# A change to a kernel

A Trainium2 kernel in Tile. Each change is traced through the code before it is run; then its result is given, and at the end why.

## The inputs

From the reference program:

~~~python
kernel_name = 'mk_seq_preln_d2_jaxref_r8_d271b7'
~~~

The reference program's inputs, by name, type and shape:

~~~text
L0_attn_u: float32 [8, 512, 128]
L0_attn_W_in: float32 [128, 128]
L0_attn_W_out: float32 [128, 128]
L0_attn_Wp: float32 [384, 128]
L0_attn_bp: float32 [384]
L0_attn_alpha_log: float32 [128]
L0_attn_delta_bias: float32 [128]
L0_attn_log_gamma: float32 []
L0_ffn_W: float32 [8, 128, 128]
L0_ffn_b: float32 [8, 128]
L0_ffn_logits: float32 [8]
L0_ffn_u: float32 [8]
L1_attn_ln_g: float32 [128]
L1_attn_ln_b: float32 [128]
L1_attn_w_qkvb: float32 [128, 512]
L1_attn_b_qkvb: float32 [512]
L1_attn_w_out: float32 [128, 128]
L1_attn_b_out: float32 [128]
L1_ffn_w_router: float32 [128, 8]
L1_ffn_w1: float32 [8, 128, 512]
L1_ffn_b1: float32 [8, 512]
L1_ffn_w2: float32 [8, 512, 128]
L1_ffn_b2: float32 [8, 128]
~~~

## The kernel

This version passes the check below. Parts that the changes do not touch are left out, as marked.

~~~python
from collections import deque
from contextlib import ExitStack, contextmanager
import concourse.bass as bass
import concourse.tile as tile
from concourse import mybir
from concourse.masks import make_identity
from concourse._compat import with_exitstack
F32 = mybir.dt.float32
U32 = mybir.dt.uint32
I32 = mybir.dt.int32
AF = mybir.ActivationFunctionType
ALU = mybir.AluOpType
AX = mybir.AxisListType
P = 128
NH = 16
DH = 8
TC = 64
QT = TC // 4
BL = 4
NR = 2 * DH
NE = 8
NHB = 4
SQUARINGS = 24
GROUPS = (2, 2, 2, 1, 1)
TINY = 1e-30
LN_EPS = 1e-5
NORM_EPS = 1e-6
EPS_A = 1e-4
EPS = 1e-12
# ... lines 30 to 57 left out
):
    nc = tc.nc
    B, T, D = u.shape
    NT = TC // QT
    NG = T // TC
    N = B * TC
    NB = N // BL
    QN = B * QT
    QB = QT // BL
    CH = [i for i, n in enumerate(GROUPS) for _ in range(n)]
    assert len(CH) == NG
    MAXT = max(GROUPS) * NT
    def blocks_of(n):
        return (2 * n * N - NE) // P + NE
    MAXB = blocks_of(max(GROUPS))
    const = ctx.enter_context(tc.tile_pool(name="const", bufs=1))
    pipe = ctx.enter_context(tc.tile_pool(name="pipe", bufs=1))
    small = ctx.enter_context(tc.tile_pool(name="small", bufs=2))
    scanp = ctx.enter_context(tc.tile_pool(name="scan", bufs=3))
    dram = ctx.enter_context(tc.tile_pool(name="dram", bufs=2, space=bass.MemoryType.DRAM))
    tables = ctx.enter_context(tc.tile_pool(name="tables", bufs=1, space=bass.MemoryType.DRAM))
    kept_p = ctx.enter_context(tc.tile_pool(name="kept_p", bufs=6, space=bass.MemoryType.DRAM))
    ps_mm = ctx.enter_context(tc.tile_pool(name="ps_mm", bufs=2, space=bass.MemoryType.PSUM))
    ps_st = ctx.enter_context(tc.tile_pool(name="ps_st", bufs=1, space=bass.MemoryType.PSUM))
    ps_h = ctx.enter_context(tc.tile_pool(name="ps_h", bufs=2, space=bass.MemoryType.PSUM))
    ps_o = ctx.enter_context(tc.tile_pool(name="ps_o", bufs=2, space=bass.MemoryType.PSUM))
    def ctile(shape, name, dtype=F32):
        return const.tile(shape, dtype, tag=name, name=name)
    def ptile(shape, tag, bufs=1, dtype=F32):
        return pipe.tile(shape, dtype, tag=tag, name=tag, bufs=bufs)
    def stile(shape, tag, dtype=F32):
        return small.tile(shape, dtype, tag=tag, name=tag)
    def gtile(shape, tag, dtype=F32):
        return small.tile(shape, dtype, tag=tag, name=tag, bufs=1)
    def mm_tile():
        return ps_mm.tile([P, N], F32, tag="mm", name="mm")
    def ph_tile():
        return ps_h.tile([P, N], F32, tag="ph", name="ph")
    def po_tile():
        return ps_o.tile([P, N], F32, tag="po", name="po")
    def of_sequence(tile_, g, dram_):
        for b in range(B):
            yield (
                tile_[b * QT : (b + 1) * QT],
                dram_[b, g * TC : (g + 1) * TC, :].rearrange("(q t) d -> t q d", t=QT),
            )
    def load_x(g):
        x = ptile([P, NT, D], "x")
        for dst, src in of_sequence(x, g, u):
            nc.sync.dma_start(dst, src)
        return x
    w_both = ptile([P, 2, P], "hid", 3)
    nc.sync.dma_start(w_both[:, 0, :], W_in)
    nc.sync.dma_start(w_both[:, 1, :], W_out)
    first_x = load_x(0)
    wp_raw = ptile([P, 3, D], "hid", 3)
    nc.sync.dma_start(wp_raw, Wp.rearrange("(c p) d -> p c d", p=P))
    R_BP, R_AL, R_DB, R_G, R_B, R_QKVB, R_B1 = 0, 3, 4, 5, 6, 7, 11
    n_rows = R_B1 + NE * NHB
    rows = ptile([n_rows, P], "hid", 3)
# ... lines 118 to 122 left out
    lg_col = ctile([P, 1], "lg_col")
# ... lines 124 to 127 left out
    wqkvb = ctile([P, 4 * P], "wqkvb")
# ... lines 129 to 141 left out
    ident = ctile([P, P], "ident")
    make_identity(nc, ident)
    ones = ctile([P, P], "ones")
# ... lines 145 to 149 left out
    head_ones = ctile([P, P], "head_ones")
    nc.gpsimd.memset(head_ones, 1.0)
    for base_, step in ((0, 1), (DH - 1, -1)):
# ... lines 153 to 189 left out
    st = [ps_st.tile([P, N], F32, tag=f"st{i}", name=f"st{i}") for i in range(2)]
    NS = DH * B * (BL + 1)
    def terms(n):
        return st[n % 2][:, 0:NS].rearrange("p (jb s) -> p jb s", s=BL + 1)
    def w_of(n):
        return st[n % 2][:, NS : NS + B * BL].rearrange("p (b t) -> p b t", t=BL)
# ... lines 196 to 211 left out
    wT = ctile([P, 5, P], "wT")
# ... lines 213 to 222 left out
    nc.vector.tensor_copy(cols, pr[:, P : P + n_rows])
    def col(r):
        return cols[:, r : r + 1]
    FW = NHB * P + NHB
    w1b_dram = tables.tile([NE * P, FW], F32, tag="w1b_dram", name="w1b_dram")
# ... lines 228 to 232 left out
    dbias = ctile([P, 1], "dbias")
    nc.vector.tensor_add(dbias, col(R_BP), col(R_DB))
    nbq = ctile([P, 1], "nbq")
    nc.vector.tensor_scalar_mul(nbq, col(R_QKVB), -1.0)
    def softplus(dst, absx, relux):
        nc.scalar.activation(absx, absx, AF.Exp, scale=-1.0)
        nc.scalar.activation(absx, absx, AF.Ln, bias=1.0)
        nc.gpsimd.tensor_add(dst, absx, relux)
# ... lines 241 to 257 left out
    nc.scalar.activation(ex, ex, AF.Ln, scale=-1.0)
# ... lines 259 to 271 left out
    for dst, src, row in (
        (wsel, ffn_W.rearrange("e d f -> (e d) f"), w_row),
        (bsel, ffn_b, b_row),
    ):
# ... lines 276 to 281 left out
    sp = ctile([P, 24], "sp")
    smax, rmax, tr0, rtr, sums, lam, sig = (sp[:, i : i + 2] for i in (0, 2, 4, 6, 8, 12, 14))
    nc.vector.tensor_reduce(smax, w_both, AX.X, ALU.max, apply_absolute_value=True)
    pm = ph_tile()
    nc.tensor.transpose(pm[0:2, 0:P], smax, ident)
    diag = ctile([2, 4], "diag")
    nc.vector.tensor_reduce(diag[:, 0:1], pm[0:2, 0:P], AX.X, ALU.max)
    nc.vector.tensor_scalar(diag[:, 2:4], ident[0:2, 0:2], diag[:, 0:1], None, ALU.mult)
    pm = ph_tile()
    nc.tensor.matmul(pm[:, 0:2], lhsT=ones[0:2, :], rhs=diag[:, 2:4], start=True, stop=True)
    nc.vector.tensor_scalar_max(smax, pm[:, 0:2], TINY)
    nc.vector.reciprocal(rmax, smax)
    a0 = ptile([P, 2, P], "x3T")
    sq_tmp = ptile([P, 2, P], "yb")
    def over_both(v):
        return v.unsqueeze(2).to_broadcast([P, 2, P])
    def trace_of(dst, src, masks):
        nc.vector.tensor_mul(sq_tmp, src, masks)
        part = stile([P, 2], "part")
        nc.vector.tensor_reduce(part, sq_tmp, AX.X, ALU.add)
        pt = ph_tile()
        nc.tensor.matmul(pt[:, 0:2], lhsT=ones, rhs=part, start=True, stop=True)
        nc.vector.tensor_scalar_max(dst, pt[:, 0:2], TINY)
    def squared(src):
        pq = ph_tile()
        for i in range(2):
            nc.tensor.matmul(
                pq[:, i * P : (i + 1) * P], lhsT=src[:, i, :], rhs=src[:, i, :], start=True, stop=True
            )
        return pq[:, 0 : 2 * P].rearrange("p (i k) -> p i k", k=P)
    eye_both = ident.unsqueeze(1).to_broadcast([P, 2, P])
    cur = ptile([P, 2, P], "xbT", 2)
    nc.vector.tensor_mul(cur, w_both, over_both(rmax))
    for step in range(SQUARINGS + 1):
        sq = squared(cur)
        cur = a0 if step == 0 else ptile([P, 2, P], "xbT", 2)
        if step % 3 == 0:
            nc.vector.tensor_copy(cur, sq)
            trace_of(tr0 if step == 0 else rtr, cur, eye_both)
            nc.vector.reciprocal(rtr, tr0 if step == 0 else rtr)
            nc.vector.tensor_mul(cur, cur, over_both(rtr))
        else:
            nc.vector.tensor_copy(cur, sq)
    trace_of(sums, cur, a0)
    trace_of(rtr, cur, eye_both)
    nc.vector.reciprocal(rtr, rtr)
    nc.vector.tensor_mul(lam, sums, rtr)
    nc.vector.tensor_mul(lam, lam, tr0)
    half = ctile([P, 2], "half")
    nc.vector.memset(half, 0.5)
    nc.gpsimd.tensor_tensor(sig, lam, half, ALU.pow)
    nc.gpsimd.tensor_mul(sig, sig, smax)
    nc.gpsimd.tensor_scalar_max(sig, sig, 1.0)
    gain = ctile([P, 1], "gain")
    nc.gpsimd.tensor_mul(gain, sig[:, 0:1], sig[:, 1:2])
    nc.vector.reciprocal(gain, gain)
    nc.scalar.activation(lg_col, lg_col, AF.Exp)
    nc.gpsimd.tensor_mul(gain, gain, lg_col)
    def statistics(src, part):
        st = stile([P, NT, 6], "st" + part)
        mv = stile([P, NT, 2], "mv" + part)
        for i in range(NT):
            nc.vector.bn_stats(st[:, i, :], src[:, i, :])
            nc.vector.bn_aggr(mv[:, i, :], st[:, i, :])
        rstd = stile([P, NT], "rstd" + part)
        nc.gpsimd.tensor_scalar_add(rstd, mv[:, :, 1], LN_EPS)
        nc.gpsimd.tensor_tensor(rstd, rstd, mhalf, ALU.pow)
        return mv, rstd
    def normalised(src, mv, rstd, part, bufs=1):
        shift = stile([P, NT], "shift" + part)
        nc.vector.scalar_tensor_tensor(shift, mv[:, :, 0], -1.0, rstd, ALU.mult, ALU.mult)
        xn = ptile([P, NT, D], "xn" + part, bufs)
        for i in range(NT):
            nc.scalar.activation(
                xn[:, i, :], src[:, i, :], AF.Identity, bias=shift[:, i : i + 1], scale=rstd[:, i : i + 1]
            )
        return xn
    def transposed(xn, psum=mm_tile):
        pt = psum()
        for i in range(NT):
            nc.tensor.transpose(pt[:, i * P : (i + 1) * P], xn[:, i, :], ident)
        return pt
    def project(weights, xT):
        pt = mm_tile()
        nc.tensor.matmul(pt, lhsT=weights, rhs=xT, start=True, stop=True)
        return pt
    def tokens_out(xT, weights, psum=mm_tile):
        pt = psum()
        for i in range(NT):
            nc.tensor.matmul(
                pt[:, i * P : (i + 1) * P], lhsT=xT[:, i * P : (i + 1) * P], rhs=weights, start=True, stop=True
            )
        return pt.rearrange("p (i d) -> p i d", d=D)
    def over_tiles(v):
        return v.unsqueeze(1).to_broadcast([P, NT, D])
    z_prev = None
    def ssm(x):
        nonlocal z_prev
        mv, rstd = statistics(x, "a")
        xT = ptile([P, N], "xT")
        nc.scalar.copy(xT, transposed(normalised(x, mv, rstd, "a")))
        pd = project(wT[:, 0, :], xT)
        t1 = ptile([P, N], "a1")
        t2 = ptile([P, N], "a2")
        nc.vector.tensor_scalar(t2, pd, dbias, 0.0, ALU.add, ALU.max)
        nc.scalar.preload_act_table_set("natural_log_exp_and_others")
        nc.scalar.activation(t1, pd, AF.Abs, bias=dbias)
        softplus(t1, t1, t2)
        nc.scalar.activation(t1, t1, AF.Exp, scale=nalpha)
        nc.vector.tensor_scalar_min(t1, t1, 1.0 - EPS_A)
        tb = ptile([P, N], "a3")
        nc.scalar.activation(tb, project(wT[:, 1, :], xT), AF.Tanh, bias=col(R_BP + 1))
        tcc = ptile([P, N], "a4")
        nc.scalar.activation(tcc, project(wT[:, 2, :], xT), AF.Tanh, bias=col(R_BP + 2))
        a2 = ptile([P, N], "a5")
        nc.scalar.activation(a2, t1, AF.Square)
        r = ptile([P, N], "a6")
        nc.scalar.activation(r, tb, AF.Square)
        p = ptile([P, N], "a7")
        nc.scalar.activation(p, tcc, AF.Square)
        nc.gpsimd.tensor_add(p, p, a2)
        nc.gpsimd.tensor_mul(a2, a2, r)
        d = t2
        nc.vector.tensor_sub(d, p, r)
        nc.vector.tensor_mul(d, d, d)
        nc.vector.scalar_tensor_tensor(d, a2, 4.0, d, ALU.mult, ALU.add)
        nc.scalar.activation(d, d, AF.Ln, bias=eps_col)
        nc.scalar.activation(d, d, AF.Exp, scale=0.5)
        nc.gpsimd.tensor_add(p, p, r)
# ... lines 411 to 414 left out
        nc.scalar.activation(p, p, AF.Exp, scale=-0.5)
        def by_quarter(v):
            return v.rearrange("p (q b t) -> p q b t", b=B, t=QT)
        def steps_of(v):
            return v.rearrange("p b (q t) -> p q b t", t=QT)
# ... lines 420 to 422 left out
        drive = ptile([P, B, TC + 1], "drive")
# ... lines 424 to 428 left out
        else:
            nc.vector.tensor_copy(drive[:, :, 0:1], z_prev[:, :, TC : TC + 1])
# ... lines 431 to 438 left out
        z_prev = z
        nc.gpsimd.tensor_mul(by_quarter(r), by_quarter(tcc), steps_of(z[:, :, 0:TC]))
        x1 = ptile([P, NT, D], "x1")
        nc.vector.scalar_tensor_tensor(x1, tokens_out(r, wT[:, 4, :]), gain, x, ALU.mult, ALU.add)
        return x1
    def linear(x1):
        mv, rstd = statistics(x1, "a")
        xT = ptile([P, N], "xT")
        nc.vector.tensor_copy(xT, transposed(normalised(x1, mv, rstd, "a")))
        x1b = ptile([P, NT, D], "a3")
        nc.gpsimd.tensor_add(x1b, x1, over_tiles(bsel))
        x2 = ptile([P, NT, D], "x2", 2)
        nc.vector.tensor_add(x2, tokens_out(xT, wsel), x1b)
        return x2
    def by_block(v):
        return v.rearrange("p (k t) -> p k t", t=BL)
    def delta_in(g, x2):
        mv, rstd = statistics(x2, "b")
        rstd2 = stile([P, NT], "rstd2")
        nc.gpsimd.tensor_mul(rstd2, rstd, rstd)
        nc.gpsimd.tensor_mul(rstd2, rstd2, mv[:, :, 1])
        nc.gpsimd.tensor_scalar_add(rstd2, rstd2, LN_EPS)
        nc.gpsimd.tensor_tensor(rstd2, rstd2, mhalf, ALU.pow)
        xin = normalised(x2, mv, rstd, "b")
        xh = ptile([P, NT, D], "xh")
        for i in range(NT):
# ... lines 465 to 467 left out
        nc.gpsimd.tensor_add(base, base, over_tiles(bout_bc))
        nT = ptile([P, N], "b1")
        nc.scalar.activation(nT, transposed(xh), AF.Identity, bias=col(R_B), scale=col(R_G))
        kn = ptile([P, N], "kn")
        n2 = ptile([P, N], "b2")
        pk_ = project(wqkvb[:, P : 2 * P], nT)
        nc.scalar.activation(kn, pk_, AF.Identity, bias=col(R_QKVB + 1))
        nc.scalar.activation(n2, pk_, AF.Square, bias=col(R_QKVB + 1))
        pn = project(head_ones, n2)
        nc.vector.tensor_scalar_max(n2, pn, NORM_EPS * NORM_EPS)
        nc.scalar.activation(n2, n2, AF.Ln)
        nc.scalar.activation(n2, n2, AF.Exp, scale=-0.5)
        nc.gpsimd.tensor_mul(kn, kn, n2)
        qn = ptile([P, N], "qn")
        nc.scalar.activation(qn, project(wqkvb[:, 0:P], nT), AF.Identity, bias=nbq, scale=-1.0)
        beta = ptile([P, N], "beta")
        nc.scalar.activation(beta, project(wqkvb[:, 3 * P : 4 * P], nT), AF.Sigmoid, bias=col(R_QKVB + 3))
        vals = ptile([P, N], "vals")
        nc.scalar.activation(
            vals, project(wqkvb[:, 2 * P : 3 * P], nT), AF.Identity, bias=col(R_QKVB + 2)
        )
        scratch = dram.tile([2, NT, P, QN], F32, tag="scratch", name="scratch")
        for x, src in enumerate((qn, kn)):
# ... lines 491 to 494 left out
        pa, pb, pc, pd = (ptile([P, N], t) for t in ("b3", "b4", "b2", "b5"))
        nc.gpsimd.tensor_mul(pa, qn, kn)
        pb, pc, pd = by_block(pb), by_block(pc), by_block(pd)
# ... lines 498 to 504 left out
        planes = qk_planes[g % 2]
        flat = lambda v: v.rearrange("p k t -> p (k t)")
        a1 = ptile([P, NB, 4], "b6")
        an = ptile([P, NB, 4], "b1")
        a2, n2_ = an[:, :, 0:2], an[:, :, 2:4]
        ps = by_block(project(head_ones, flat(pd)))
        nc.scalar.copy(a1, ps)
        ps = by_block(project(head_ones, flat(pc)))
        nc.scalar.copy(a2, ps[:, :, 2:4])
        nc.scalar.copy(by_block(planes[:, 1, :])[:, :, 2:4], ps[:, :, 0:2])
        nc.scalar.mul(tm[:, :, 0 : BL * BL : BL + 1], bb, -1.0)
# ... lines 516 to 525 left out
        nc.gpsimd.tensor_sub(a1[:, :, 3:4], a1[:, :, 3:4], n2_[:, :, 0:1])
        nc.gpsimd.tensor_mul(tm[:, :, 12:13], a1[:, :, 3:4], bb[:, :, 0:1])
        nc.scalar.copy(planes[:, 3, :], project(head_ones, pa))
        ps = by_block(project(head_ones, flat(pb)))
        nc.scalar.copy(by_block(planes[:, 2, :])[:, :, 1:4], ps[:, :, 0:3])
        nc.scalar.copy(by_block(planes[:, 0, :])[:, :, 3:4], ps[:, :, 3:4])
        return scratch, vals, base
# ... lines 533 to 535 left out
    def behind(ins):
        traced = nc.cur_bb.bb.instructions
        last = traced[-1]
        yield
        start = next(k for k in reversed(range(len(traced))) if traced[k] is last) + 1
        for i in traced[start:]:
            tc.add_manual_dep(
                i,
                ins.name,
                mybir.DependencyInfo(mybir.DependencyClass.NoSync, mybir.DependencyReason.DATA),
                reason="behind",
            )
    def quarter_done(ins):
        with behind(ins):
            for _ in range(1 + (len(later) > 4)):
                if later:
                    later.popleft()()
            if soon:
                soon.popleft()()
    def delta_rule(g, scratch, vals, base):
        nonlocal n_block
        tm = t_mats[g % 2].rearrange("p (q b k) s -> p q b k s", q=NT, b=B)
        x3 = ptile([P, NT, D], "x3", 2)
        for q in range(NT):
            cols_q = slice(q * QN, (q + 1) * QN)
            kq = scanp.tile([P, NR * QN], F32, tag="kq", name="kq")
# ... lines 562 to 577 left out
            for k in range(QB):
# ... lines 579 to 586 left out
                prod = scanp.tile([P, B, BL, BL], F32, tag="prod", name="prod", bufs=1)
# ... lines 588 to 618 left out
    def route(g, x3, group):
        mv, rstd = statistics(x3, "e")
        x3n = normalised(x3, mv, rstd, "e", 2)
        x3T = ptile([P, N], "x3T")
        nc.vector.tensor_copy(x3T, transposed(x3n, po_tile))
        pl = po_tile()
        for i in range(NT):
            nc.tensor.matmul(
                pl[:, i * NE : (i + 1) * NE], lhsT=x3T[:, i * P : (i + 1) * P], rhs=wr, start=True, stop=True
            )
        pl = pl[:, 0 : NT * NE].rearrange("p (i e) -> p i e", e=NE)
        def over_experts(v):
            return v.unsqueeze(2).to_broadcast([P, NT, NE])
        stat = stile([P, NT], "stat")
        prob = stile([P, NT, NE], "prob")
        nc.vector.tensor_reduce(stat, pl, AX.X, ALU.max)
        nc.vector.tensor_sub(prob, pl, over_experts(stat))
        nc.scalar.activation(prob, prob, AF.Exp)
        nc.vector.tensor_reduce(stat, prob, AX.X, ALU.add)
        nc.vector.reciprocal(stat, stat)
        nc.vector.tensor_mul(prob, prob, over_experts(stat))
        best = small.tile([P, NT, 8], F32, tag="best", name="best", bufs=6)
        besti = stile([P, NT, 8], "besti", U32)
        bestf = stile([P, NT, 8], "bestf")
        for i in range(NT):
            nc.vector.max(out=best[:, i, :], in_=prob[:, i, :])
            nc.vector.max_index(out=besti[:, i, :], in_max=best[:, i, :], in_values=prob[:, i, :])
        nc.vector.tensor_copy(bestf, besti)
        both = stile([P, NT, NE], "both")
        tiles = slice(len(group["chunks"]) * NT, (len(group["chunks"]) + 1) * NT)
        for c in range(2):
            nc.vector.tensor_tensor(
                group["chosen"][:, c, tiles, :],
                iota8.unsqueeze(1).to_broadcast([P, NT, NE]),
                over_experts(bestf[:, :, c]),
                ALU.is_equal,
            )
        nc.vector.tensor_add(
            group["taken"][:, :, tiles].rearrange("p e i -> p i e"),
            group["chosen"][:, 0, tiles, :],
            group["chosen"][:, 1, tiles, :],
        )
        nc.vector.tensor_mul(
            both, prob, group["taken"][:, :, tiles].rearrange("p e i -> p i e")
        )
        pt = po_tile()
        for i in range(NT):
            nc.tensor.transpose(pt[0:NE, i * P : (i + 1) * P], both[:, i, :], ident)
        probT = ptile([NE, N], "x3T")
        nc.scalar.copy(probT, pt[0:NE, :])
        acc = ptile([P, NT, D], "acc")
        nc.vector.tensor_add(acc, tokens_out(probT, b2_sb, po_tile), x3)
        kept = kept_p.tile([NT, P, D], F32, tag="kept", name="kept")
        nc.sync.dma_start(kept.rearrange("q p d -> p q d"), acc)
        group["chunks"].append((g, x3n, best, kept))
    n_done = []
    places = [
        tables.tile([MAXB * P, D], F32, tag=f"places{i}", name=f"places{i}") for i in range(2)
    ]
    zeros = ptile([P, D], "yb")
    nc.vector.memset(zeros, 0.0)
    for table in places:
# ... lines 681 to 683 left out
    def new_group(n):
        nt = n * NT
        return {
            "n": n,
            "n_routed": 0,
            "chunks": [],
            "chosen": stile([P, 2, MAXT, NE], "chosen")[:, :, 0:nt, :],
            "taken": stile([P, NE * MAXT], "taken")[:, 0 : NE * nt].rearrange("p (e i) -> p e i", e=NE),
        }
    def experts(group):
        n = group["n"]
        nt, nblk = n * NT, blocks_of(n)
# ... lines 696 to 733 left out
        dest = small.tile([P, 2, MAXT], U32, tag="dest", name="dest", bufs=4)
# ... lines 735 to 744 left out
        where = small.tile([1, 2, MAXB], I32, tag="where", name="where", bufs=4)[:, :, 0:nblk]
        for i, size in enumerate((NHB * P, P)):
            nc.vector.tensor_scalar(where[:, i], expert, NE - 1.0, float(size), ALU.min, ALU.mult)
        table = places[len(n_done) % 2]
        n_done.append(n)
        results = dram.tile([MAXB * P, D], F32, tag="results", name="results")
        def scatter():
            for k, (_, x3n, _, _) in enumerate(group["chunks"]):
                for c in range(2):
                    for i in range(NT):
                        nc.gpsimd.indirect_dma_start(
                            out=table[0 : nblk * P, :],
                            out_offset=bass.IndirectOffsetOnAxis(
                                ap=dest[:, c, k * NT + i : k * NT + i + 1], axis=0
                            ),
                            in_=x3n[:, i, :],
                            in_offset=None,
                        )
            later.extend(computing)
        soon.append(scatter)
        computing = []
        def of_blocks(engine, values, size):
            return nc.values_load_multi_w_load_instructions(
                values,
                engines=[engine],
                min_val=0,
                max_val=(NE - 1) * size,
                skip_runtime_bounds_check_because="an expert's number is at most NE - 1 by ALU.min",
            )[1]
        w2_f = w2_sb.rearrange("p e c o -> p (e c o)")
        quads = {}
        def hidden_of(j):
            j0, i = j - j % 4, j % 4
            m = min(4, nblk - j0)
            if i == 0:
                xb = ptile([P, 4, D], "xb", 2)[:, 0:m]
                nc.sync.dma_start(xb, table[j0 * P : (j0 + m) * P].rearrange("(j p) d -> p j d", p=P))
                pt = po_tile()
                for k in range(m):
                    nc.tensor.transpose(pt[:, k * P : (k + 1) * P], xb[:, k, :], ident)
                xbT = ptile([P, N], "xbT", 2)[:, 0 : m * P]
                nc.vector.tensor_copy(xbT, pt[:, 0 : m * P])
                ats = of_blocks(mybir.EngineType.PE, where[:, 0, j0 : j0 + m], NHB * P)
                row_ats = of_blocks(mybir.EngineType.SP, where[:, 1, j0 : j0 + m], P)
                quads[j0] = xbT, ats, row_ats
            xbT, ats, row_ats = quads[j0]
            w1b = ptile([P, FW], "w1b", 4)
            nc.sync.dma_start(w1b, w1b_dram[bass.ds(row_ats[i], P), :])
            ph = ph_tile()
            hid = ptile([P, N], "hid", 3)
            for c in range(NHB):
                cs = slice(c * P, (c + 1) * P)
                nc.tensor.matmul(
                    ph[:, cs], lhsT=w1b[:, cs], rhs=xbT[:, i * P : (i + 1) * P], start=True, stop=True
                )
            for c in range(NHB):
                cs = slice(c * P, (c + 1) * P)
                nc.scalar.activation(
                    hid[:, cs], ph[:, cs], AF.Gelu_apprx_tanh, bias=w1b[:, NHB * P + c : NHB * P + c + 1]
                )
            return hid
        hids = {}
        def four(j0):
            m = min(4, nblk - j0)
            if j0 == 0:
                hids[0] = hidden_of(0)
            po = po_tile()
            for i in range(m):
                j = j0 + i
                if j + 1 < nblk:
                    hids[j + 1] = hidden_of(j + 1)
                hid, at = hids.pop(j), quads[j0][1][i]
                for c in range(NHB):
                    nc.tensor.matmul(
                        po[:, i * P : (i + 1) * P],
                        lhsT=hid[:, c * P : (c + 1) * P],
                        rhs=w2_f[:, bass.ds(at + c * P, P)],
                        start=(c == 0),
                        stop=(c == NHB - 1),
                    )
            yb = ptile([P, 4, D], "yb")[:, 0:m]
            nc.vector.tensor_copy(yb, po[:, 0 : m * P].rearrange("p (j d) -> p j d", d=D))
            nc.sync.dma_start(results[j0 * P : (j0 + m) * P].rearrange("(j p) d -> p j d", p=P), yb)
        for j0 in range(0, nblk, 4):
            computing.append(lambda j0=j0: four(j0))
        backs = {}
        def fetch(k):
            kept = group["chunks"][k][3]
            acc = ptile([P, NT, D], "fin")
            nc.sync.dma_start(acc, kept.rearrange("q p d -> p q d"))
            back = [ptile([P, NT, D], f"back{c}") for c in range(2)]
            for c in range(2):
                for i in range(NT):
                    nc.gpsimd.indirect_dma_start(
                        out=back[c][:, i, :],
                        out_offset=None,
                        in_=results[0 : nblk * P, :],
                        in_offset=bass.IndirectOffsetOnAxis(
                            ap=dest[:, c, k * NT + i : k * NT + i + 1], axis=0
                        ),
                    )
            backs[k] = acc, back
        def finish(k):
            g, _, best, _ = group["chunks"][k]
            acc, back = backs[k]
            for c in range(2):
                for i in range(NT):
                    nc.vector.scalar_tensor_tensor(
                        acc[:, i, :], back[c][:, i, :], best[:, i, c : c + 1], acc[:, i, :], ALU.mult, ALU.add
                    )
            for src, dst in of_sequence(acc, g, out):
                nc.sync.dma_start(dst, src)
        for k in range(n):
            computing += [lambda k=k: fetch(k), lambda k=k: finish(k)]
    group = new_group(GROUPS[0])
    def after(g, x3):
        nonlocal group
        mine = group
        soon.append(lambda: route(g, x3, mine))
        mine["n_routed"] += 1
        if mine["n_routed"] == mine["n"]:
            filled = group
            soon.append(lambda: experts(filled))
            if g + 1 < NG:
                group = new_group(GROUPS[CH[g + 1]])
    def first_layers(g):
        return linear(ssm(first_x if g == 0 else load_x(g)))
    x2s = {0: first_layers(0)}
    ready = delta_in(0, x2s.pop(0))
    x2s[1] = first_layers(1)
    x3 = None
    for g in range(NG):
# ... lines 877 to 879 left out
        if g + 2 < NG:
            x2s[g + 2] = first_layers(g + 2)
        if g > 0:
            after(g - 1, x3)
        x3 = delta_rule(g, *now)
# ... lines 885 to 887 left out
_INS = [
# ... lines 889 to 912 left out
_OUTS = [((8, 512, 128), "float32")]
def kernel(**inputs):
# ... lines 915 to 921 left out
    for name in _INS:
# ... lines 923 to 925 left out
        args.append(nc.dram_tensor(f"in_{name}_dram", a.shape, _mybir.dt.from_np(a.dtype), kind="ExternalInput").ap())
    for i, (shape, dtype) in enumerate(_OUTS):
        dt = _mybir.dt.from_np(_np.dtype(dtype))
        args.append(nc.dram_tensor(f"out_{i}_dram", shape, dt, kind="ExternalOutput").ap())
# ... lines 930 to 935 left out
~~~

## The check

Each version is built for the chip and then run in the instruction-level simulator with its race detector on. The run must end, and the outputs must be finite and agree with the reference within bounds. A version can fail by a data race, a semaphore race, a deadlock, NaN or inf, wrong values, a read of memory that it has not written, or a refusal by the build. The simulator fills memory that was never written with NaN and refuses most reads of bytes that still belong to an earlier tile. Tile gives a tile its slot at its first write; tiles of one tag take their slots in the order in which the code first writes them, while other ready work may be reordered; a deadlock over slots is found when the kernel is built. The race detector takes semaphore waits and drains, with what follows from them, as order. Queue order serves between TensorE's matmuls and transposes, except in the row-tile case below; on another engine it does not order a compute instruction's write after an earlier compute instruction's read, whatever the distance. It also counts as data races, when nothing orders them, two engines on one PSUM bank and 32-partition quadrant, reads included; two matmuls from different row tiles of one tiling mode into one bank and quadrant; and two Pool instructions in which different Q7 cores both read or both write the same 16 partitions, the cores being counted from each operand's start partition. A wait on an engine's compute instruction covers its earlier compute instructions. Most reads of SBUF or PSUM bytes last written under another tensor's name are refused, padding included.

## Change 1, to the kernel above

~~~diff
--- before.py
+++ after.py
@@ -56,6 +56,7 @@
     b2: bass.AP,
     out: bass.AP,
 ):
+    ctx.enter_context(tc.block(schedule_with_timeline_sim=True))
     nc = tc.nc
     B, T, D = u.shape
     NT = TC // QT
@@ -77,7 +78,7 @@
     dram = ctx.enter_context(tc.tile_pool(name="dram", bufs=2, space=bass.MemoryType.DRAM))
     tables = ctx.enter_context(tc.tile_pool(name="tables", bufs=1, space=bass.MemoryType.DRAM))
     kept_p = ctx.enter_context(tc.tile_pool(name="kept_p", bufs=6, space=bass.MemoryType.DRAM))
-    ps_mm = ctx.enter_context(tc.tile_pool(name="ps_mm", bufs=2, space=bass.MemoryType.PSUM))
+    ps_mm = ctx.enter_context(tc.tile_pool(name="ps_mm", bufs=1, space=bass.MemoryType.PSUM))
     ps_st = ctx.enter_context(tc.tile_pool(name="ps_st", bufs=1, space=bass.MemoryType.PSUM))
     ps_h = ctx.enter_context(tc.tile_pool(name="ps_h", bufs=2, space=bass.MemoryType.PSUM))
     ps_o = ctx.enter_context(tc.tile_pool(name="ps_o", bufs=2, space=bass.MemoryType.PSUM))
@@ -91,10 +92,26 @@
         return small.tile(shape, dtype, tag=tag, name=tag, bufs=1)
     def mm_tile():
         return ps_mm.tile([P, N], F32, tag="mm", name="mm")
+    def md_tile():
+        return ps_mm.tile([P, N], F32, tag="md", name="md")
     def ph_tile():
         return ps_h.tile([P, N], F32, tag="ph", name="ph")
     def po_tile():
         return ps_o.tile([P, N], F32, tag="po", name="po")
+    EARLY = {
+        "x": ("xb", 4),
+        "xna": ("w1b", 3),
+        "xT": ("w1b", 3),
+        "a1": ("hid", 3),
+        "a2": ("hid", 3),
+        "a3": ("hid", 3),
+        "a4": ("xb", 4),
+        "a5": ("xb", 4),
+        "a6": ("xb", 4),
+        "a7": ("w1b", 3),
+    }
+    def is_early(g):
+        return g in (1, 3)
     def of_sequence(tile_, g, dram_):
         for b in range(B):
             yield (
@@ -102,11 +119,11 @@
                 dram_[b, g * TC : (g + 1) * TC, :].rearrange("(q t) d -> t q d", t=QT),
             )
     def load_x(g):
-        x = ptile([P, NT, D], "x")
+        x = ptile([P, NT, D], *EARLY["x"]) if is_early(g) else ptile([P, NT, D], "x")
         for dst, src in of_sequence(x, g, u):
             nc.sync.dma_start(dst, src)
         return x
-    w_both = ptile([P, 2, P], "hid", 3)
+    w_both = ptile([P, 2, P], "acc")
     nc.sync.dma_start(w_both[:, 0, :], W_in)
     nc.sync.dma_start(w_both[:, 1, :], W_out)
     first_x = load_x(0)
@@ -232,8 +249,14 @@
     )
     dbias = ctile([P, 1], "dbias")
     nc.vector.tensor_add(dbias, col(R_BP), col(R_DB))
+    half_b = ctile([P, 1], "half_b")
+    nc.vector.tensor_scalar_mul(half_b, col(R_QKVB + 3), 0.5)
     nbq = ctile([P, 1], "nbq")
     nc.vector.tensor_scalar_mul(nbq, col(R_QKVB), -1.0)
+    def ln_exp_after(ins):
+        load = nc.scalar.preload_act_table_set("natural_log_exp_and_others")
+        no_wait = mybir.DependencyInfo(mybir.DependencyClass.NoSync, mybir.DependencyReason.DATA)
+        tc.add_manual_dep(load.ins, ins.ins.name, no_wait, reason="once issued")
     def softplus(dst, absx, relux):
         nc.scalar.activation(absx, absx, AF.Exp, scale=-1.0)
         nc.scalar.activation(absx, absx, AF.Ln, bias=1.0)
@@ -279,64 +302,6 @@
             in_=src,
             in_offset=bass.IndirectOffsetOnAxis(ap=row[:, :1], axis=0),
         )
-    sp = ctile([P, 24], "sp")
-    smax, rmax, tr0, rtr, sums, lam, sig = (sp[:, i : i + 2] for i in (0, 2, 4, 6, 8, 12, 14))
-    nc.vector.tensor_reduce(smax, w_both, AX.X, ALU.max, apply_absolute_value=True)
-    pm = ph_tile()
-    nc.tensor.transpose(pm[0:2, 0:P], smax, ident)
-    diag = ctile([2, 4], "diag")
-    nc.vector.tensor_reduce(diag[:, 0:1], pm[0:2, 0:P], AX.X, ALU.max)
-    nc.vector.tensor_scalar(diag[:, 2:4], ident[0:2, 0:2], diag[:, 0:1], None, ALU.mult)
-    pm = ph_tile()
-    nc.tensor.matmul(pm[:, 0:2], lhsT=ones[0:2, :], rhs=diag[:, 2:4], start=True, stop=True)
-    nc.vector.tensor_scalar_max(smax, pm[:, 0:2], TINY)
-    nc.vector.reciprocal(rmax, smax)
-    a0 = ptile([P, 2, P], "x3T")
-    sq_tmp = ptile([P, 2, P], "yb")
-    def over_both(v):
-        return v.unsqueeze(2).to_broadcast([P, 2, P])
-    def trace_of(dst, src, masks):
-        nc.vector.tensor_mul(sq_tmp, src, masks)
-        part = stile([P, 2], "part")
-        nc.vector.tensor_reduce(part, sq_tmp, AX.X, ALU.add)
-        pt = ph_tile()
-        nc.tensor.matmul(pt[:, 0:2], lhsT=ones, rhs=part, start=True, stop=True)
-        nc.vector.tensor_scalar_max(dst, pt[:, 0:2], TINY)
-    def squared(src):
-        pq = ph_tile()
-        for i in range(2):
-            nc.tensor.matmul(
-                pq[:, i * P : (i + 1) * P], lhsT=src[:, i, :], rhs=src[:, i, :], start=True, stop=True
-            )
-        return pq[:, 0 : 2 * P].rearrange("p (i k) -> p i k", k=P)
-    eye_both = ident.unsqueeze(1).to_broadcast([P, 2, P])
-    cur = ptile([P, 2, P], "xbT", 2)
-    nc.vector.tensor_mul(cur, w_both, over_both(rmax))
-    for step in range(SQUARINGS + 1):
-        sq = squared(cur)
-        cur = a0 if step == 0 else ptile([P, 2, P], "xbT", 2)
-        if step % 3 == 0:
-            nc.vector.tensor_copy(cur, sq)
-            trace_of(tr0 if step == 0 else rtr, cur, eye_both)
-            nc.vector.reciprocal(rtr, tr0 if step == 0 else rtr)
-            nc.vector.tensor_mul(cur, cur, over_both(rtr))
-        else:
-            nc.vector.tensor_copy(cur, sq)
-    trace_of(sums, cur, a0)
-    trace_of(rtr, cur, eye_both)
-    nc.vector.reciprocal(rtr, rtr)
-    nc.vector.tensor_mul(lam, sums, rtr)
-    nc.vector.tensor_mul(lam, lam, tr0)
-    half = ctile([P, 2], "half")
-    nc.vector.memset(half, 0.5)
-    nc.gpsimd.tensor_tensor(sig, lam, half, ALU.pow)
-    nc.gpsimd.tensor_mul(sig, sig, smax)
-    nc.gpsimd.tensor_scalar_max(sig, sig, 1.0)
-    gain = ctile([P, 1], "gain")
-    nc.gpsimd.tensor_mul(gain, sig[:, 0:1], sig[:, 1:2])
-    nc.vector.reciprocal(gain, gain)
-    nc.scalar.activation(lg_col, lg_col, AF.Exp)
-    nc.gpsimd.tensor_mul(gain, gain, lg_col)
     def statistics(src, part):
         st = stile([P, NT, 6], "st" + part)
         mv = stile([P, NT, 2], "mv" + part)
@@ -347,10 +312,11 @@
         nc.gpsimd.tensor_scalar_add(rstd, mv[:, :, 1], LN_EPS)
         nc.gpsimd.tensor_tensor(rstd, rstd, mhalf, ALU.pow)
         return mv, rstd
-    def normalised(src, mv, rstd, part, bufs=1):
+    def normalised(src, mv, rstd, part, xn=None):
         shift = stile([P, NT], "shift" + part)
         nc.vector.scalar_tensor_tensor(shift, mv[:, :, 0], -1.0, rstd, ALU.mult, ALU.mult)
-        xn = ptile([P, NT, D], "xn" + part, bufs)
+        if xn is None:
+            xn = ptile([P, NT, D], "xn" + part)
         for i in range(NT):
             nc.scalar.activation(
                 xn[:, i, :], src[:, i, :], AF.Identity, bias=shift[:, i : i + 1], scale=rstd[:, i : i + 1]
@@ -361,8 +327,8 @@
         for i in range(NT):
             nc.tensor.transpose(pt[:, i * P : (i + 1) * P], xn[:, i, :], ident)
         return pt
-    def project(weights, xT):
-        pt = mm_tile()
+    def project(weights, xT, psum=mm_tile):
+        pt = psum()
         nc.tensor.matmul(pt, lhsT=weights, rhs=xT, start=True, stop=True)
         return pt
     def tokens_out(xT, weights, psum=mm_tile):
@@ -375,36 +341,44 @@
     def over_tiles(v):
         return v.unsqueeze(1).to_broadcast([P, NT, D])
     z_prev = None
-    def ssm(x):
+    def scanned(x, early):
         nonlocal z_prev
+        psum = mm_tile
+        def temporary(name):
+            return ptile([P, N], *EARLY[name]) if early else ptile([P, N], name)
+        def project(weights, xT):
+            pt = psum()
+            nc.tensor.matmul(pt, lhsT=weights, rhs=xT, start=True, stop=True)
+            return pt
         mv, rstd = statistics(x, "a")
-        xT = ptile([P, N], "xT")
-        nc.scalar.copy(xT, transposed(normalised(x, mv, rstd, "a")))
+        xn = temporary("xna").rearrange("p (i d) -> p i d", d=D)
+        xT = temporary("xT")
+        nc.scalar.copy(xT, transposed(normalised(x, mv, rstd, "a", xn), psum))
+        tb = temporary("a3")
+        nc.scalar.activation(tb, project(wT[:, 1, :], xT), AF.Tanh, bias=col(R_BP + 1))
+        tcc = temporary("a4")
+        tanh_c = nc.scalar.activation(tcc, project(wT[:, 2, :], xT), AF.Tanh, bias=col(R_BP + 2))
+        ln_exp_after(tanh_c)
         pd = project(wT[:, 0, :], xT)
-        t1 = ptile([P, N], "a1")
-        t2 = ptile([P, N], "a2")
+        t1 = temporary("a1")
+        t2 = temporary("a2")
         nc.vector.tensor_scalar(t2, pd, dbias, 0.0, ALU.add, ALU.max)
-        nc.scalar.preload_act_table_set("natural_log_exp_and_others")
         nc.scalar.activation(t1, pd, AF.Abs, bias=dbias)
         softplus(t1, t1, t2)
         nc.scalar.activation(t1, t1, AF.Exp, scale=nalpha)
         nc.vector.tensor_scalar_min(t1, t1, 1.0 - EPS_A)
-        tb = ptile([P, N], "a3")
-        nc.scalar.activation(tb, project(wT[:, 1, :], xT), AF.Tanh, bias=col(R_BP + 1))
-        tcc = ptile([P, N], "a4")
-        nc.scalar.activation(tcc, project(wT[:, 2, :], xT), AF.Tanh, bias=col(R_BP + 2))
-        a2 = ptile([P, N], "a5")
+        a2 = temporary("a5")
         nc.scalar.activation(a2, t1, AF.Square)
-        r = ptile([P, N], "a6")
+        r = temporary("a6")
         nc.scalar.activation(r, tb, AF.Square)
-        p = ptile([P, N], "a7")
+        p = temporary("a7")
         nc.scalar.activation(p, tcc, AF.Square)
         nc.gpsimd.tensor_add(p, p, a2)
         nc.gpsimd.tensor_mul(a2, a2, r)
         d = t2
         nc.vector.tensor_sub(d, p, r)
-        nc.vector.tensor_mul(d, d, d)
-        nc.vector.scalar_tensor_tensor(d, a2, 4.0, d, ALU.mult, ALU.add)
+        nc.scalar.activation(d, d, AF.Square)
+        ln_exp_after(nc.vector.scalar_tensor_tensor(d, a2, 4.0, d, ALU.mult, ALU.add))
         nc.scalar.activation(d, d, AF.Ln, bias=eps_col)
         nc.scalar.activation(d, d, AF.Exp, scale=0.5)
         nc.gpsimd.tensor_add(p, p, r)
@@ -427,7 +401,7 @@
         if z_prev is None:
             nc.vector.memset(drive[:, :, 0:1], 0.0)
         else:
-            nc.vector.tensor_copy(drive[:, :, 0:1], z_prev[:, :, TC : TC + 1])
+            nc.vector.tensor_copy(drive[:, :, 0:1], z_prev)
         nc.vector.tensor_tensor_scan(
             z.rearrange("p b t -> p (b t)"),
             decay.rearrange("p b t -> p (b t)"),
@@ -436,8 +410,11 @@
             ALU.mult,
             ALU.add,
         )
-        z_prev = z
+        z_prev = stile([P, B, 1], "z_prev")
+        nc.gpsimd.tensor_copy(z_prev, z[:, :, TC : TC + 1])
         nc.gpsimd.tensor_mul(by_quarter(r), by_quarter(tcc), steps_of(z[:, :, 0:TC]))
+        return r
+    def ssm_out(x, r):
         x1 = ptile([P, NT, D], "x1")
         nc.vector.scalar_tensor_tensor(x1, tokens_out(r, wT[:, 4, :]), gain, x, ALU.mult, ALU.add)
         return x1
@@ -447,44 +424,51 @@
         nc.vector.tensor_copy(xT, transposed(normalised(x1, mv, rstd, "a")))
         x1b = ptile([P, NT, D], "a3")
         nc.gpsimd.tensor_add(x1b, x1, over_tiles(bsel))
-        x2 = ptile([P, NT, D], "x2", 2)
+        x2 = ptile([P, NT, D], "x2")
         nc.vector.tensor_add(x2, tokens_out(xT, wsel), x1b)
-        return x2
+        kept = kept_p.tile([NT, P, D], F32, tag="x2", name="x2_kept")
+        nc.sync.dma_start(kept.rearrange("q p d -> p q d"), x2)
+        return kept
     def by_block(v):
         return v.rearrange("p (k t) -> p k t", t=BL)
     def delta_in(g, x2):
+        kept, x2 = x2, ptile([P, NT, D], "x2b")
+        nc.sync.dma_start(x2, kept.rearrange("q p d -> p q d"))
         mv, rstd = statistics(x2, "b")
+        def project_md(weights, xT):
+            return project(weights, xT, md_tile)
         rstd2 = stile([P, NT], "rstd2")
         nc.gpsimd.tensor_mul(rstd2, rstd, rstd)
         nc.gpsimd.tensor_mul(rstd2, rstd2, mv[:, :, 1])
         nc.gpsimd.tensor_scalar_add(rstd2, rstd2, LN_EPS)
         nc.gpsimd.tensor_tensor(rstd2, rstd2, mhalf, ALU.pow)
         xin = normalised(x2, mv, rstd, "b")
-        xh = ptile([P, NT, D], "xh")
+        xh = ptile([P, NT, D], "b3")
         for i in range(NT):
             nc.scalar.mul(xh[:, i, :], xin[:, i, :], rstd2[:, i : i + 1])
         base = ptile([P, NT, D], "base", 2)
         nc.gpsimd.tensor_add(base, x2, xin)
         nc.gpsimd.tensor_add(base, base, over_tiles(bout_bc))
         nT = ptile([P, N], "b1")
-        nc.scalar.activation(nT, transposed(xh), AF.Identity, bias=col(R_B), scale=col(R_G))
+        nc.scalar.activation(nT, transposed(xh, md_tile), AF.Identity, bias=col(R_B), scale=col(R_G))
         kn = ptile([P, N], "kn")
         n2 = ptile([P, N], "b2")
-        pk_ = project(wqkvb[:, P : 2 * P], nT)
+        pk_ = project_md(wqkvb[:, P : 2 * P], nT)
         nc.scalar.activation(kn, pk_, AF.Identity, bias=col(R_QKVB + 1))
         nc.scalar.activation(n2, pk_, AF.Square, bias=col(R_QKVB + 1))
-        pn = project(head_ones, n2)
-        nc.vector.tensor_scalar_max(n2, pn, NORM_EPS * NORM_EPS)
+        pn = project_md(head_ones, n2)
+        ln_exp_after(nc.vector.tensor_scalar_max(n2, pn, NORM_EPS * NORM_EPS))
         nc.scalar.activation(n2, n2, AF.Ln)
         nc.scalar.activation(n2, n2, AF.Exp, scale=-0.5)
         nc.gpsimd.tensor_mul(kn, kn, n2)
         qn = ptile([P, N], "qn")
-        nc.scalar.activation(qn, project(wqkvb[:, 0:P], nT), AF.Identity, bias=nbq, scale=-1.0)
+        nc.scalar.activation(qn, project_md(wqkvb[:, 0:P], nT), AF.Identity, bias=nbq, scale=-1.0)
         beta = ptile([P, N], "beta")
-        nc.scalar.activation(beta, project(wqkvb[:, 3 * P : 4 * P], nT), AF.Sigmoid, bias=col(R_QKVB + 3))
+        nc.scalar.activation(beta, project_md(wqkvb[:, 3 * P : 4 * P], nT), AF.Tanh, bias=half_b, scale=0.5)
+        nc.vector.tensor_scalar(beta, beta, 0.5, 0.5, ALU.mult, ALU.add)
         vals = ptile([P, N], "vals")
         nc.scalar.activation(
-            vals, project(wqkvb[:, 2 * P : 3 * P], nT), AF.Identity, bias=col(R_QKVB + 2)
+            vals, project_md(wqkvb[:, 2 * P : 3 * P], nT), AF.Identity, bias=col(R_QKVB + 2)
         )
         scratch = dram.tile([2, NT, P, QN], F32, tag="scratch", name="scratch")
         for x, src in enumerate((qn, kn)):
@@ -507,9 +491,9 @@
         a1 = ptile([P, NB, 4], "b6")
         an = ptile([P, NB, 4], "b1")
         a2, n2_ = an[:, :, 0:2], an[:, :, 2:4]
-        ps = by_block(project(head_ones, flat(pd)))
+        ps = by_block(project_md(head_ones, flat(pd)))
         nc.scalar.copy(a1, ps)
-        ps = by_block(project(head_ones, flat(pc)))
+        ps = by_block(project_md(head_ones, flat(pc)))
         nc.scalar.copy(a2, ps[:, :, 2:4])
         nc.scalar.copy(by_block(planes[:, 1, :])[:, :, 2:4], ps[:, :, 0:2])
         nc.scalar.mul(tm[:, :, 0 : BL * BL : BL + 1], bb, -1.0)
@@ -525,8 +509,8 @@
         nc.gpsimd.tensor_sub(a1[:, :, 3:4], a1[:, :, 3:4], a2[:, :, 1:2])
         nc.gpsimd.tensor_sub(a1[:, :, 3:4], a1[:, :, 3:4], n2_[:, :, 0:1])
         nc.gpsimd.tensor_mul(tm[:, :, 12:13], a1[:, :, 3:4], bb[:, :, 0:1])
-        nc.scalar.copy(planes[:, 3, :], project(head_ones, pa))
-        ps = by_block(project(head_ones, flat(pb)))
+        nc.scalar.copy(planes[:, 3, :], project_md(head_ones, pa))
+        ps = by_block(project_md(head_ones, flat(pb)))
         nc.scalar.copy(by_block(planes[:, 2, :])[:, :, 1:4], ps[:, :, 0:3])
         nc.scalar.copy(by_block(planes[:, 0, :])[:, :, 3:4], ps[:, :, 3:4])
         return scratch, vals, base
@@ -618,7 +602,7 @@
         return x3
     def route(g, x3, group):
         mv, rstd = statistics(x3, "e")
-        x3n = normalised(x3, mv, rstd, "e", 2)
+        x3n = normalised(x3, mv, rstd, "e", ptile([P, NT, D], "xne", 2))
         x3T = ptile([P, N], "x3T")
         nc.vector.tensor_copy(x3T, transposed(x3n, po_tile))
         pl = po_tile()
@@ -748,11 +732,12 @@
         table = places[len(n_done) % 2]
         n_done.append(n)
         results = dram.tile([MAXB * P, D], F32, tag="results", name="results")
+        scattered = []
         def scatter():
             for k, (_, x3n, _, _) in enumerate(group["chunks"]):
                 for c in range(2):
                     for i in range(NT):
-                        nc.gpsimd.indirect_dma_start(
+                        rows_out = nc.gpsimd.indirect_dma_start(
                             out=table[0 : nblk * P, :],
                             out_offset=bass.IndirectOffsetOnAxis(
                                 ap=dest[:, c, k * NT + i : k * NT + i + 1], axis=0
@@ -760,6 +745,9 @@
                             in_=x3n[:, i, :],
                             in_offset=None,
                         )
+                        for before_ in scattered:
+                            tc.declare_no_dep(rows_out.ins, before_, reason="every row has places of its own")
+                        scattered.append(rows_out.ins.name)
             later.extend(computing)
         soon.append(scatter)
         computing = []
@@ -771,25 +759,38 @@
                 max_val=(NE - 1) * size,
                 skip_runtime_bounds_check_because="an expert's number is at most NE - 1 by ALU.min",
             )[1]
+        xbs = {}
+        to_load = deque(range(0, nblk, 4))
+        def load():
+            while to_load and len(xbs) < 4:
+                j0 = to_load.popleft()
+                m = min(4, nblk - j0)
+                xbs[j0] = ptile([P, 4, D], "xb", 4)[:, 0:m]
+                rows_in = nc.gpsimd.dma_start(
+                    xbs[j0], table[j0 * P : (j0 + m) * P].rearrange("(j p) d -> p j d", p=P)
+                )
+                for before_ in scattered:
+                    wait = mybir.DependencyInfo(mybir.DependencyClass.Sync, mybir.DependencyReason.DATA)
+                    tc.add_manual_dep(rows_in.ins, before_, wait, reason="the rows of all tiles")
         w2_f = w2_sb.rearrange("p e c o -> p (e c o)")
         quads = {}
         def hidden_of(j):
             j0, i = j - j % 4, j % 4
             m = min(4, nblk - j0)
             if i == 0:
-                xb = ptile([P, 4, D], "xb", 2)[:, 0:m]
-                nc.sync.dma_start(xb, table[j0 * P : (j0 + m) * P].rearrange("(j p) d -> p j d", p=P))
+                xb = xbs.pop(j0)
+                load()
                 pt = po_tile()
                 for k in range(m):
                     nc.tensor.transpose(pt[:, k * P : (k + 1) * P], xb[:, k, :], ident)
                 xbT = ptile([P, N], "xbT", 2)[:, 0 : m * P]
-                nc.vector.tensor_copy(xbT, pt[:, 0 : m * P])
+                nc.scalar.copy(xbT, pt[:, 0 : m * P])
                 ats = of_blocks(mybir.EngineType.PE, where[:, 0, j0 : j0 + m], NHB * P)
-                row_ats = of_blocks(mybir.EngineType.SP, where[:, 1, j0 : j0 + m], P)
+                row_ats = of_blocks(mybir.EngineType.Activation, where[:, 1, j0 : j0 + m], P)
                 quads[j0] = xbT, ats, row_ats
             xbT, ats, row_ats = quads[j0]
-            w1b = ptile([P, FW], "w1b", 4)
-            nc.sync.dma_start(w1b, w1b_dram[bass.ds(row_ats[i], P), :])
+            w1b = ptile([P, FW], "w1b", 3)
+            nc.scalar.dma_start(w1b, w1b_dram[bass.ds(row_ats[i], P), :])
             ph = ph_tile()
             hid = ptile([P, N], "hid", 3)
             for c in range(NHB):
@@ -823,8 +824,9 @@
                         stop=(c == NHB - 1),
                     )
             yb = ptile([P, 4, D], "yb")[:, 0:m]
-            nc.vector.tensor_copy(yb, po[:, 0 : m * P].rearrange("p (j d) -> p j d", d=D))
-            nc.sync.dma_start(results[j0 * P : (j0 + m) * P].rearrange("(j p) d -> p j d", p=P), yb)
+            nc.scalar.copy(yb, po[:, 0 : m * P].rearrange("p (j d) -> p j d", d=D))
+            nc.scalar.dma_start(results[j0 * P : (j0 + m) * P].rearrange("(j p) d -> p j d", p=P), yb)
+        computing.append(load)
         for j0 in range(0, nblk, 4):
             computing.append(lambda j0=j0: four(j0))
         backs = {}
@@ -848,10 +850,9 @@
             g, _, best, _ = group["chunks"][k]
             acc, back = backs[k]
             for c in range(2):
-                for i in range(NT):
-                    nc.vector.scalar_tensor_tensor(
-                        acc[:, i, :], back[c][:, i, :], best[:, i, c : c + 1], acc[:, i, :], ALU.mult, ALU.add
-                    )
+                weight = best[:, :, c : c + 1].to_broadcast([P, NT, D])
+                nc.gpsimd.tensor_mul(back[c], back[c], weight)
+                nc.gpsimd.tensor_add(acc, acc, back[c])
             for src, dst in of_sequence(acc, g, out):
                 nc.sync.dma_start(dst, src)
         for k in range(n):
@@ -867,20 +868,95 @@
             soon.append(lambda: experts(filled))
             if g + 1 < NG:
                 group = new_group(GROUPS[CH[g + 1]])
+    xs, scans = {0: first_x}, {}
+    def scan(g):
+        if g > 0:
+            xs[g] = load_x(g)
+        scans[g] = scanned(xs[g], is_early(g))
     def first_layers(g):
-        return linear(ssm(first_x if g == 0 else load_x(g)))
+        return linear(ssm_out(xs.pop(g), scans.pop(g)))
+    sp = ctile([P, 24], "sp")
+    smax, rmax, rtr, sums, lam, sig = (sp[:, i : i + 2] for i in (0, 2, 6, 8, 12, 14))
+    nc.vector.tensor_reduce(smax, w_both, AX.X, ALU.max, apply_absolute_value=True)
+    pm = ph_tile()
+    nc.tensor.transpose(pm[0:2, 0:P], smax, ident)
+    diag = ctile([2, 4], "diag")
+    nc.vector.tensor_reduce(diag[:, 0:1], pm[0:2, 0:P], AX.X, ALU.max)
+    nc.vector.tensor_scalar(diag[:, 2:4], ident[0:2, 0:2], diag[:, 0:1], None, ALU.mult)
+    pm = ph_tile()
+    nc.tensor.matmul(pm[:, 0:2], lhsT=ones[0:2, :], rhs=diag[:, 2:4], start=True, stop=True)
+    nc.vector.tensor_scalar_max(smax, pm[:, 0:2], TINY)
+    nc.vector.reciprocal(rmax, smax)
+    part = ctile([P, 4], "part")
+    half = ctile([P, 2], "half")
+    nc.vector.memset(half, 0.5)
+    def spectral(i, copied, scaled):
+        c = slice(i, i + 1)
+        junk = ptile([P, P], ("x3T", "fin")[i])
+        def power():
+            return ptile([P, P], ("xbT", "xne")[i], 2)
+        def total(x, y, column):
+            nc.vector.tensor_mul(junk, x, y)
+            nc.vector.tensor_reduce(part[:, 2 * column + i : 2 * column + i + 1], junk, AX.X, ALU.add)
+            at = ph_tile()[:, 0:1]
+            nc.tensor.matmul(
+                at, lhsT=ones, rhs=part[:, 2 * column + i : 2 * column + i + 1], start=True, stop=True
+            )
+            return at
+        cur, a0 = power(), ptile([P, P], f"back{i}")
+        scaled(cur, w_both[:, i, :], rmax[:, c])
+        factor = None
+        for step in range(SQUARINGS + 1):
+            bank = po_tile()
+            nc.tensor.matmul(bank[:, 0:P], lhsT=cur, rhs=cur, start=True, stop=True)
+            if step % 2 == 0 and step < SQUARINGS:
+                trace = total(cur, cur, 0)
+                nc.vector.tensor_scalar_max(rtr[:, c], trace, TINY)
+                nc.vector.reciprocal(rtr[:, c], rtr[:, c])
+                nc.vector.tensor_mul(rtr[:, c], rtr[:, c], rtr[:, c])
+            cur = a0 if step == 0 else power()
+            if step % 2 == 1:
+                scaled(cur, bank[:, 0:P], rtr[:, c])
+            else:
+                copied(cur, bank[:, 0:P])
+            yield
+        nc.vector.tensor_copy(sums[:, c], total(cur, a0, 0))
+        nc.vector.tensor_scalar_max(rtr[:, c], total(cur, ident, 1), TINY)
+        nc.vector.reciprocal(rtr[:, c], rtr[:, c])
+        yield
+    def vector_scaled(dst, src, by):
+        nc.vector.tensor_scalar_mul(dst, src, by)
+    for _ in zip(
+        spectral(0, nc.vector.tensor_copy, vector_scaled), spectral(1, nc.scalar.copy, nc.scalar.mul)
+    ):
+        pass
+    nc.vector.tensor_mul(lam, sums, rtr)
+    nc.gpsimd.tensor_tensor(sig, lam, half, ALU.pow)
+    nc.gpsimd.tensor_mul(sig, sig, smax)
+    nc.gpsimd.tensor_scalar_max(sig, sig, 1.0)
+    gain = ctile([P, 1], "gain")
+    nc.gpsimd.tensor_mul(gain, sig[:, 0:1], sig[:, 1:2])
+    nc.vector.reciprocal(gain, gain)
+    nc.scalar.activation(lg_col, lg_col, AF.Exp)
+    nc.gpsimd.tensor_mul(gain, gain, lg_col)
+    scan(0)
+    scan(1)
     x2s = {0: first_layers(0)}
     ready = delta_in(0, x2s.pop(0))
     x2s[1] = first_layers(1)
     x3 = None
+    upto = 2
     for g in range(NG):
         now = ready
         if g + 1 < NG:
             ready = delta_in(g + 1, x2s.pop(g + 1))
-        if g + 2 < NG:
-            x2s[g + 2] = first_layers(g + 2)
         if g > 0:
             after(g - 1, x3)
+        for _ in range(2 if g == 0 else 1):
+            if upto < NG:
+                scan(upto)
+                x2s[upto] = first_layers(upto)
+                upto += 1
         x3 = delta_rule(g, *now)
     after(NG - 1, x3)
     while soon or later:
~~~

### Trace

**Step 1. The hunks in order.**
- A scheduling block option is entered first.
- `ps_mm` goes to bufs=1 and gains a second tag `md`. `EARLY` maps ten temporaries onto `xb` (4), `w1b` (3) and `hid` (3).
- `load_x` may use `xb`. `w_both` moves to tag `acc`.
- `half_b` and `ln_exp_after` are new. The spectral block moves down and is rewritten.
- `normalised` takes a tile, and `project` takes a PSUM source.
- `ssm` splits into `scanned` and `ssm_out`. `z_prev` becomes a small tile.
- x2 goes through DRAM to `x2b`. `xh` moves to `b3`. Sigmoid becomes tanh. `delta_in` uses `md`.
- Scatters are declared independent, and `load` prefetches on Pool with manual waits.
- w1b and result DMAs move to the scalar queue, two copies move to ScalarE, and `finish` moves to Pool.
- The main loop is reordered.

**Step 2. PSUM room.** `mm` 1, `md` 1, `st0` and `st1` 2, `ph` 2, `po` 2: 8 banks of [128, 512] fp32 at 2 KiB each. All eight are used and none is exceeded.

**Step 3. Can one slot of `mm` or `md` deadlock?** In `scanned` the transposes are copied out, then tb, tcc and pd follow, each read before the next first write. `pd` has two readers on two engines, and Tile serialises a same-bank pair. In `delta_in`, `pk_` has both its reads before `pn`, and `ps` of `pc` has both copies before `project_md(head_ones, pa)`. No printed reader of an old tile needs its successor. The unseen lines of `delta_rule` are not guessed at.

**Step 4. SBUF sum.** `xb` gains two slots (+4 KiB). `w1b` loses one (−2080 B), `x2` loses one (−2 KiB), `x2b` adds 2 KiB and `xh` drops 2 KiB. The net is about zero plus tiny tiles, so the growth is small.

**Step 5. The `EARLY` slots.** A scan at g=1 takes `xb` for x, a4, a5, a6 (four of four), `w1b` for xna, xT, a7 (three of three), and `hid` for a3, a1, a2 (three of three). Each tag is filled exactly and no fifth tile is asked for.
- r (a6) and x live until `ssm_out`. `linear` uses plain `xT`, `xna`, `a3`, so it asks nothing of these tags.
- Main order: scan(0), scan(1), first_layers(0), delta_in(0), first_layers(1). Scan(0) holds `x` and `a6`. Scan(1) touches neither.
- Trip g=0 runs scan(2), first_layers(2), scan(3), first_layers(3). Trip g=1 runs scan(4), a middle trip g=4 runs scan(7), and g=7 runs none.
- The first `experts` needs routes 0 and 1, hence g=2 or later, after both early scans. Setup tiles in `hid` (`wp_raw`, `rows`) are consumed before them.

**Step 6. Does x2s hold what `delta_in` pops?** Trip g pops g+1: trip 0 pops 1, trip 1 pops 2 (made in trip 0), trip 2 pops 3 (made in trip 0), trip 6 pops 7 (made in trip 4). At most three are waiting. The write and the read of `x2_kept` are tracked on one tile, so a semaphore orders them.

**Step 7. z_prev.** `z_prev = stile([P, B, 1], "z_prev")` is written by Pool from `z[:, :, TC : TC + 1]` and read in the next scan into `drive[:, :, 0:1]`. The shapes agree, two slots suffice, and scans run 0 to 7 in order. For g=0 the memset branch is taken.

**Step 8. Sigmoid.** tanh(0.5x + 0.5b) with `half_b` = 0.5·col(10), then ·0.5+0.5, equals sigmoid(x+b). `half_b` is written at setup.

**Step 9. Is the spectral value still right?** With W scaled by 1/smax, step 0 gives A = WᵀW in a0, unscaled. `total(cur, cur, 0)` on W is tr A, and rtr = 1/tr². Step 1 scales A² by that, giving (A/trA)². Step 2 takes tr(cur²) and copies cur². Step 3 scales by its inverse square. Step 24 copies only.
- Range: after an odd step the trace is at least 1/128, so tr(cur²) ≥ about 4.8e-7 and the squared inverse is at most about 4e12, finite.
- lam = tr(cur·a0)/tr(cur). The old a0 was divided by tr0 and lam multiplied back, so dropping `tr0` cancels.
- There are 25 squarings in both.
- `zip` makes 26 pairs. The 27th request stops on generator 0, when generator 1 already stands past its last work, so both columns of `sums` and `rtr` are written.

**Step 10. Slots there.** `power()` alternates two slots of `xbT` and `xne`. The a0 tiles hold `back0` and `back1`, and junk holds `x3T` and `fin`. Each step writes a `po` bank and copies it out. Trace tiles in `ph` are read at once. `part` columns 2·column+i are distinct per chain. `nc.scalar.mul` with a [P,1] scale is legal. `gain` is bound before `ssm_out` is first called.

**Step 11. Scatters without mutual order.** Do two DMAs write one row? Each index in `dest` names a place of its own, as the reason states, though the computation of `dest` is left out and unchanged. For a reader, `load` adds a `Sync` dependency on every name in `scattered`. `scatter` runs before `later.extend(computing)`, so for n=2 the list already has 16 names.

**Step 12. Scatter 2 against older accesses.** If tracking keeps only the last writer, is scatter 2 ordered after the zero fill or an older group's loads? Scatter 1 carries those waits on the Pool queue, and scatter 2 is issued from the same queue after it if trace order holds. A wait there precedes the issue of the later DMA. Reordering of ready scatters by the new scheduling option would leave a gap. The printed lines do not show that happening, and the older loads lie a whole group earlier. This stays a residual risk.

**Step 13. `load` before the popped tile is read.** n=2 gives 2040//128+8 = 23 blocks, six quads. The first load takes quads 0 to 12. hidden_of(0) pops quad 0 and then `load` names quad 16, whose write needs quad 0's slot. The release depends on all accessors, the later-traced transposes included. Those need only quad 0's data and a `po` slot, so there is no cycle. Quad 20 follows likewise, then `to_load` is empty. With n=1 there are 15 blocks, four quads, all loaded at once.

**Step 14. Queues and registers.** `row_ats` is now loaded on Activation and used by `nc.scalar.dma_start`, a matching engine. Three w1b slots cover block j+1 being loaded while block j is finishing, since w1b is released by its own activations.

**Step 15. `finish`.** Pool multiplies `back[c]` in SBUF by `best[:, :, c : c + 1].to_broadcast`, and adds into acc. No PSUM is touched, all operands start at partition 0, and the Pool read after write gets a wait from Tile. The sum is the same as before.

**Step 16. `ln_exp_after`.** The NoSync edge only fixes order. A needed table load is placed anyway, so a late preload costs time only. `xh` in `b3` is fully read by the transposes before `pa` takes it.

**Step 17. Weighing.** No certain fault was met. The riskiest new access is the unordered scatter into `table`, read by `load`. It is closed by `tc.add_manual_dep(rows_in.ins, before_, wait, ...)` over all of `scattered`, and by distinct rows. The remaining doubts are a race over the table (step 12) and a slot cycle in unseen lines. The forecast is a pass.

Verdict before the run: it passes the check (chance of passing: 75 in 100).

### Result

The version passed the check. It also gave the right result on a Trainium2 chip.

## Why change 1 passed

A near version was refused by the build:

~~~text
ValueError: I-3800: Engine Pool is invalid for TensorScalarPtr instruction. Must be DVE. A scalar_tensor_tensor runs only on the Vector engine (DVE), and the compiler refuses the program. Use nc.vector.scalar_tensor_tensor
  line 597, in delta_rule: quarter_done(last.ins)
  line 532, in quarter_done: later.popleft()()
  line 847, in <lambda>: computing += [lambda k=k: fetch(k), lambda k=k: finish(k)]
  line 841, in finish: nc.gpsimd.scalar_tensor_tensor(
~~~

From that version to this one (the hunks that bear on the fault; 14 others are left out):

~~~diff
--- before.py
+++ after.py
@@ -838,8 +851,7 @@
             acc, back = backs[k]
             for c in range(2):
-                for i in range(NT):
-                    nc.gpsimd.scalar_tensor_tensor(
-                        acc[:, i, :], back[c][:, i, :], best[:, i, c : c + 1], acc[:, i, :], ALU.mult, ALU.add
-                    )
+                weight = best[:, :, c : c + 1].to_broadcast([P, NT, D])
+                nc.gpsimd.tensor_mul(back[c], back[c], weight)
+                nc.gpsimd.tensor_add(acc, acc, back[c])
             for src, dst in of_sequence(acc, g, out):
                 nc.sync.dma_start(dst, src)
~~~

The place where it could most easily have broken is `finish`, where the weighted sum moves from VectorE to Pool. The near version moved it unchanged, as `nc.gpsimd.scalar_tensor_tensor(`. The build refused it: "Engine Pool is invalid for TensorScalarPtr instruction. Must be DVE". That rule comes from the message, and the traceback ends in `finish`. No printed skill page states it.

This version splits the fused operation. `nc.gpsimd.tensor_mul(back[c], back[c], weight)` and then `nc.gpsimd.tensor_add(acc, acc, back[c])` are two-tensor operations of a kind that Pool already runs elsewhere in the kernel. The weight is `best[:, :, c : c + 1].to_broadcast([P, NT, D])`: a [128, 4, 1] slice stretched over 128 columns, so each tile and token keeps its own factor. All operands are SBUF tiles, so the rule that GpSimd cannot access PSUM is kept. The result is still acc + back0·best0 + back1·best1. Overwriting `back[c]` is harmless, since `fetch(k)` fills fresh tiles for each chunk.

The near version stopped at the build, so its run says nothing about the other lines that differ. The declared independence of the scatters is a separate risk. On the reading side it is covered by the `Sync` dependency on every name in `scattered`. The version's own pass supports that, but the version without those waits was not run under this diff.

The trace in hindsight. The forecast was right. Step 15 bears on the real risk. It checked memory, start partition and arithmetic, but never asked whether Pool accepts the operation, so it closed the legality question only in part.

Step 6 is loose: "At most three are waiting". By count, `x2s` never holds more than two entries: 2 and 3 after trip 0, then 3 and 4 after trip 1.

The other counts hold: eight banks, 16 scatters, 23 and 15 blocks, 25 squarings, 26 pairs.

Step 12 rested on a guess about trace order and left a race over `table` open. The pass shows no race in the built schedule, not that every schedule is free of one. Step 11 leaned on the left-out computation of `dest`, and step 3 set aside the unseen lines of `delta_rule`. The build found no slot cycle.

To carry over. When a change moves work to another engine, check that the engine accepts that very instruction, not just that its operands lie in memory it can reach: here a fused `scalar_tensor_tensor` is refused on Pool, while a `tensor_mul` and a `tensor_add` with a broadcast weight are accepted.
